# A change to a kernel

A Trainium2 kernel in raw Bass. Each change is traced through the code before it is run; then its result is given, and at the end why.

## The inputs

From the reference program:

~~~python
kernel_name = 'mk_adaln_d2_jaxref_r8_7cf5be'
~~~

The reference program's inputs, by name, type and shape:

~~~text
L0_attn_x: float32 [16, 256, 128]
L0_attn_w_q: float32 [128, 128]
L0_attn_w_k: float32 [128, 32]
L0_attn_w_v: float32 [128, 32]
L0_attn_w_o: float32 [128, 128]
L0_attn_norm_w: float32 [128]
L0_ffn_gate_w: float32 [128, 8]
L0_ffn_bias: float32 [8]
L0_ffn_up_w: float32 [8, 128, 512]
L0_ffn_up_b: float32 [8, 512]
L0_ffn_down_w: float32 [8, 512, 128]
L0_ffn_down_b: float32 [8, 128]
L0_ffn_sw_up: float32 [128, 512]
L0_ffn_sb_up: float32 [512]
L0_ffn_sw_down: float32 [512, 128]
L0_ffn_sb_down: float32 [128]
L0_c: float32 [16, 128]
L0_wmod: float32 [128, 768]
L1_attn_w_ln_z: float32 [128, 128]
L1_attn_b_ln_z: float32 [128]
L1_attn_w_dt: float32 [128, 128]
L1_attn_b_dt: float32 [128]
L1_attn_w_y: float32 [128, 128]
L1_attn_b_y: float32 [128]
L1_attn_w_yact: float32 [128, 128]
L1_attn_b_yact: float32 [128]
L1_attn_h0: float32 [128]
L1_attn_w_fc: float32 [512, 128]
L1_attn_b_fc: float32 [512]
L1_attn_w_fcact: float32 [512, 128]
L1_attn_b_fcact: float32 [512]
L1_attn_w_out: float32 [128, 512]
L1_attn_b_out: float32 [128]
L1_attn_g_sio: float32 [128]
L1_attn_g_ffn: float32 [128]
L1_ffn_W_r: float32 [128, 128]
L1_ffn_W_k: float32 [128, 128]
L1_ffn_W_v: float32 [128, 128]
L1_ffn_mu_r: float32 [128]
L1_ffn_mu_k: float32 [128]
L1_c: float32 [16, 128]
L1_wmod: float32 [128, 768]
~~~

## The kernel

This version passes the check below. Parts that the changes do not touch are left out, as marked.

~~~python
from contextlib import ExitStack
import numpy as np
import concourse.bass as bass
from concourse import mybir
F = mybir.dt.float32
R = mybir.dt.float32r
B16 = mybir.dt.bfloat16
ALU = mybir.AluOpType
ACT = mybir.ActivationFunctionType
AX = mybir.AxisListType
NB, S, D = 16, 256, 128
T = NB * S
CH = 512
NCH = T // CH
# ... lines 15 to 21 stand in the diff
S_CEN = 144 + 2 * NT
NSEL = S_CEN + 128
def constants():
    c = np.zeros((128, NCONST), np.float32)
    c[:, C_ID:C_ID + 128] = np.eye(128)
    c[:, C_MEAN:C_MEAN + 128] = 1.0 / 128
    i = np.arange(8)
    theta = np.power(np.float32(10000.0), (np.float32(-2.0) * (i // 2).astype(np.float32) / np.float32(8)))
    ang = np.arange(S, dtype=np.float32)[:, None] * theta[None, :].astype(np.float32)
    rf = np.cos(ang) + np.sin(ang) * np.where(np.arange(S) % 2 == 0, -1.0, 1.0)[:, None].astype(np.float32)
    for j in range(4):
        for k in range(3):
            c[32 * j + 8 * k:32 * j + 8 * k + 8, C_RF:C_RF + S] = rf.T
        c[32 * j + 16:32 * j + 24, C_QM] = -1.0
        c[32 * j + 8:32 * j + 16, C_KM] = -1.0
        c[32 * j:32 * j + 32, C_BM + j] = 1.0
        c[32 * j + 24:32 * j + 26, C_ON + j] = 1.0
    c[:, C_L:C_L + 64] = (np.arange(8)[None, :] < np.arange(8)[:, None]).reshape(1, 64)
    c[:, C_EPS + 0] = 1e-5
    c[:, C_EPS + 1] = 1.1920929e-07
    c[:, C_EPS + 2] = 1e-6
    sel = np.zeros((128, NSEL), np.float32)
    sel[:, S_UT:S_UT + 128] = (np.arange(128)[:, None] < np.arange(128)[None, :]) / 128.0
    sel[:, S_KE:S_KE + 8] = CAP * np.arange(8)
    sel[:, S_TH:S_TH + 8] = CH * np.arange(8)
    sel[:, S_IT:S_IT + NT] = np.arange(NT)
    sel[:, S_RT:S_RT + NT] = CH * np.arange(NT)
    sel[:, S_CEN:S_CEN + 128] = np.eye(128) - 1.0 / 128
    m = np.zeros((128, 128 + 512 + 512), np.float32)
    m[:, 0:128] = np.eye(128)
    q = np.arange(128)
    m[:, 128:640] = np.tile(np.where(q[None, :] > q[:, None], NEG, 0.0), (1, 4))
# ... lines 54 to 59 stand in the diff
    "rms_var": ("PE", 0.86, None), "rms_rs": ("ACT", 0.7, "rsqrt"), "rms_norm": ("DVE", 0.8, None), "zd": ("PE", 1.72, None), "rec": ("ACT", 2.1, "sigmoid"),
    "scan": ("DVE", 2.2, None), "yam": ("PE", 0.86, None), "ya": ("ACT", 0.7, "silu"), "ym": ("PE", 0.86, None),
    "y": ("DVE", 0.8, None), "hy": ("POOL", 1.45, None), "fam": ("PE", 0.86, None), "fm": ("PE", 0.86, None),
    "fa": ("ACT", 0.7, "silu"), "f": ("DVE", 0.8, None), "mom": ("PE", 0.86, None), "mo": ("DVE", 2.6, None),
    "mix0": ("POOL", 1.9, None), "mix1": ("DVE", 2.1, None), "km": ("PE", 0.86, None), "rm": ("PE", 0.86, None),
    "kact": ("ACT", 1.3, None), "ract": ("ACT", 0.7, "sigmoid"), "v1m": ("PE", 0.86, None), "mix5": ("DVE", 1.0, None),
    "ux": ("POOL", 1.4, None), "om": ("PE", 0.46, None), "yo": ("ACT", 0.6, None), "store": ("SP", 0.1, None),
}
HOP, SWITCH = 0.15, 1.3
class Ring:
    def __init__(self, ids, ends=None):
        self.ids, self.n = list(ids), 0
        self.ends = dict(ends or {})
    def take(self, end):
        k = self.ids[self.n % len(self.ids)]
        self.n += 1
# ... lines 76 to 84 stand in the diff
        self.steps, self.count, self.nth, self.slot, self.prior = [], {}, {}, {}, {}
    def put(self, stage, *key):
        self.count[stage] = self.nth[(stage, *key)] = self.count.get(stage, 0) + 1
        self.steps.append((stage, *key))
    def take(self, ring, what, *key, end):
        self.slot[(what, *key)], self.prior[(what, *key)] = ring.take(end)
def pipeline(gens, depth):
    gens, live = list(gens), []
    while gens or live:
        if gens and len(live) < depth:
            live.append(gens.pop(0))
        for g in list(live):
            if next(g, 1) == 1:
                live.remove(g)
def arrange(P, jobs, done):
    free, table, live = {}, None, []
    for rank, job in jobs:
        live.append([rank, job, 0.0, next(job)])
    while live:
        best = None
        for x in live:
            _, _, ready, (stage, key, takes, after) = x
            engine, held, wants = HELD[stage]
            if any((s, *k) not in done for s, *k in after):
                continue
            start = max([ready, free.get(engine, 0.0)] + [done[(s, *k)] + HOP for s, *k in after])
            gone = False
            for n, (ring, *_) in enumerate(takes):
                k, when = ring.free(done)
                if k is None or sum(r is ring for r, *_ in takes) > 1 and n and len(ring.ids) < 2:
                    gone = True
                    break
                start = max(start, when + HOP)
            if gone:
                continue
            switch = SWITCH if wants and table != wants else 0.0
            score = start + switch
            if best is None or score < best[0]:
                best = (score, x, start + switch + held)
        assert best, [x[3][0:2] for x in live]
        _, x, end = best
        stage, key, takes, _ = x[3]
        engine, held, wants = HELD[stage]
        for ring, what, wkey, ends in takes:
            k, _ = ring.free(done)
            P.slot[(what, *wkey)], P.prior[(what, *wkey)] = k, ring.ends.get(k, ())
            ring.ends[k] = (ends,)
        P.put(stage, *key)
        done[(stage, *key)] = free[engine] = end
        if stage == "gather":
            done[(stage, *key)] = end = end + 2.5
        table = wants or table
        x[2] = end + HOP
        x[3] = next(x[1], None)
        if x[3] is None:
            live.remove(x)
def weave(pairs):
    live = [[g, k, 0] for g, k in pairs]
    total = max(k for _, k, _ in live)
    for i in range(total):
        for x in live:
            while x[0] is not None and x[2] * total <= i * x[1]:
                x[2] += 1
                if next(x[0], 1) == 1:
                    x[0] = None
    for x in live:
        if x[0] is not None:
            for _ in x[0]:
                pass
SIGNALS = {
# ... lines 155 to 165 left out
    "rw_tp": "rows", "rw": "rows", "xt_tp": "xt", "xs": "xt", "up": "up", "gelu": "up", "down": "down", "ev": "ev",
    "cmb": "cmb", "fin": "fin1", "fin_bk": "fin2", "moe_x": "fin3", "cen": "lc",
# ... lines 168 to 170 left out
    "fa_mm": "fam", "fa": "fa", "f_mm": "fm", "hf": "f", "mo_mm": "mom", "mo": "mo", "l1_x": "mo",
# ... lines 172 to 174 left out
def schedule():
    P = Plan()
    put, take = P.put, P.take
    R0 = Ring(range(8))
    XC, SQ, RS_ = Ring(range(6)), Ring(range(4)), Ring(range(4))
# ... lines 180 to 194 left out
    def layernorm(c, s, ring, hold=True):
        take(ring, "ln_mean", c, s, end=("xc", c, s))
        take(XC, "xc", c, s, end=("h", c, s))
        put("ln_mean", c, s)
        yield
        take(SQ, "sq", c, s, end=("var", c, s))
# ... lines 201 to 206 left out
        take(RS_, "rs", c, s, end=("normed", c, s))
# ... lines 208 to 214 left out
    def rmsnorm(c, s, ring, hold=True):
        take(SQ, "rsq", c, s, end=("rvar", c, s))
# ... lines 217 to 222 left out
        take(RS_, "rrs", c, s, end=("xn", c, s))
# ... lines 224 to 233 left out
    pipeline([modulation()] + [first(c) for c in range(NCH)], NCH + 1)
    put("wq")
    XC, SQ, RS_ = (Ring(range(n), {k: r.ends[k] for k in range(n)}) for r, n in ((XC, 4), (SQ, 2), (RS_, 2)))
    RR = Ring([0, 1, 6], R0.ends)
    RV = Ring([7], R0.ends)
    RE = Ring([0, 1], {n: R0.ends[2 + 2 * n] + R0.ends[3 + 2 * n] for n in range(2)})
    LDT = Ring(range(2))
# ... lines 241 to 321 left out
    def stage1(b):
        if b < NB:
            if b == 0:
                projs[0] = project(0)
            if b % 2 == 0:
                yield from projs.pop(b // 2)
            put("spread", b)
            yield
            yield from maxima(b)
            if b % 2 and b + 1 < NB:
                projs[(b + 1) // 2] = p = project((b + 1) // 2)
                for _ in range(3):
                    next(p)
                    yield
    for _ in stage1(0):
        pass
    for b in range(NB + 1):
        weave([(stage1(b + 1), 20), (combine(b - 1) if b > 0 else iter(()), 8), (attend(b) if b < NB else iter(()), 6),
               (norm_route(b), 13)])
    ends = {**R0.ends, **{k: RR.ends[k] for k in (0, 1, 6)}, 7: RV.ends[7]}
    for n in range(2):
# ... lines 343 to 349 stand in the diff
        yield from dispatch(NCH - 1, RX)
        put("plan_tiles")
        yield
        put("plan_bias")
        for t in range(NF):
            put("fetch", t)
        yield
        put("plan_rows")
        yield
    def turn_weights():
        for n in range(6):
            take(RX, "tw", n, end=("tw_hi", n))
            put("tw", n)
            yield
            yield
    side = last_chunk()
    blocks = [(*u, k) for u in units for k in range(4)]
# ... lines 367 to 373 stand in the diff
            take(RU, "up", kind, u, k, end=("gelu", kind, u, k))
            take(GF, "gf", kind, u, k, end=("down", kind, u, k))
            put("up", kind, u, k)
            if kind == "s" and k == 1:
# ... lines 378 to 385 stand in the diff
        if n >= LAG:
            kind, u, k = blocks[n - LAG]
            if k == 0:
                take(RD, "down", kind, u, end=("ev", kind, u))
            put("down", kind, u, k)
            if k == 3:
                put("ev", kind, u)
                if kind == "t":
                    put("store_rows", u)
# ... lines 395 to 404 stand in the diff
        yield stage("lc", c, s, takes=[(BK, "lc", (c, s), ("normed", c, s))])
        yield stage("ln_sq", c, s, takes=[(SQ, "sq", (c, s), ("var", c, s))])
        yield stage("ln_var", c, s, takes=[(BK, "ln_var", (c, s), ("rs", c, s))])
        yield stage("ln_rs", c, s, takes=[(RS_, "rs", (c, s), ("normed", c, s))])
        yield stage("ln_norm", c, s, takes=[(XC, "xc", (c, s), ("h", c, s))])
        yield stage("ln_mod", c, s)
    def rmsnorm1(c, s):
        yield stage("rms_sq", c, s, takes=[(SQ, "rsq", (c, s), ("rvar", c, s))])
        yield stage("rms_var", c, s, takes=[(BK, "rms_var", (c, s), ("rrs", c, s))])
# ... lines 414 to 421 stand in the diff
        yield from layernorm1(c, "a1")
        yield from rmsnorm1(c, "g")
        yield stage("zd", c, takes=[(BK, "z", (c,), ("z", c)), (BK, "d", (c,), ("A", c))])
        yield stage("rec", c, takes=[(SZ, "sz", (c,), ("Bz", c)), (SD, "sd", (c,), ("Bz", c)), (AA, "A", (c,), ("hs", c))])
        yield stage("scan", c, takes=[(BZ, "Bz", (c,), ("y_mm", c))])
        yield stage("ym", c, takes=[(BK, "y_bk", (c,), ("y", c))])
        yield stage("y", c, takes=[(SD, "y", (c,), ("hy", c))], after=[("ya", c)])
        yield stage("hy", c)
        yield from rmsnorm1(c, "h")
    def gate1(c):
        yield stage("yam", c, takes=[(BK, "ya_bk", (c,), ("ya", c))], after=[("rms_norm", c, "g")])
# ... lines 433 to 439 stand in the diff
                    after=[("mom", c, k - 1)] if k else [])
    def channel(c):
        yield stage("mo", c, after=[("mom", c, 3)])
        yield from layernorm1(c, "f1")
        yield stage("mix0", c, takes=[(SZ, "mr", (c,), ("r_mm", c)), (SD, "mk", (c,), ("k_mm", c))])
        yield stage("mix1", c)
        yield stage("km", c, takes=[(BK, "k_bk", (c,), ("k_act", c))])
        yield stage("kact", c, takes=[(KK, "kk", (c,), ("v1_mm", c))])
        yield stage("v1m", c, takes=[(BK, "v1", (c,), ("u", c))])
        yield stage("mix5", c, takes=[(UT, "ut", (c,), ("o_tp", c))], after=[("ract", c)])
        yield stage("ux", c)
        yield stage("om", c, takes=[(BK, "o_bk", (c,), ("yo", c))])
        yield stage("yo", c, takes=[(YO, "yo", (c,), ("yo", c))])
        yield stage("store", c)
# ... lines 454 to 461 stand in the diff
    def __init__(self, eng):
        self.eng, self.seen = eng, {}
    def wait_ge(self, sem, value):
        if self.seen.get(id(sem), 0) < value:
            self.eng.wait_ge(sem, value)
            self.seen[id(sem)] = value
def build(nc, i, out):
    ctx = ExitStack()
    with ctx:
        program(nc, i, out, ctx)
ROWS = [("L0_attn_norm_w", 1), ("L0_ffn_down_b", 8), ("L0_ffn_sb_down", 1), ("L0_ffn_up_b", 32),
        ("L0_ffn_sb_up", 4), ("L1_attn_b_ln_z", 1), ("L1_attn_b_dt", 1), ("L1_attn_b_y", 1),
        ("L1_attn_b_yact", 1), ("L1_attn_h0", 1), ("L1_attn_b_fc", 4), ("L1_attn_b_fcact", 4),
        ("L1_attn_b_out", 1), ("L1_attn_g_sio", 1), ("L1_attn_g_ffn", 1), ("L1_ffn_mu_r", 1),
        ("L1_ffn_mu_k", 1)]
PLACE, NROW = {}, 0
for _name, _k in ROWS:
    PLACE[_name] = NROW
    NROW += _k
TURN = ((0, 2), (2, 4), (6, 1), (7, 4), (11, 4), (15, 4))
NAMES = ["L1_attn_w_ln_z", "L1_attn_w_dt", "L1_attn_w_y", "L1_attn_w_yact", "L1_ffn_W_r", "L1_ffn_W_k", "L1_ffn_W_v"]
def program(nc, i, out, ctx):
    P = schedule()
    slot, prior = P.slot, P.prior
    sems = {n: ctx.enter_context(nc.semaphore("s_" + n)) for n in SIGNALS}
    def at(signal, *key):
        return sems[signal], P.nth[(SIGNALS[signal], *key)]
    def sem(name):
        return ctx.enter_context(nc.semaphore(name))
    ld_const, ld_c, ld_self, ld_wqkv, ld_masks, ld_wo, ld_gate, ld_rows_act = (
        sem("ld_" + n) for n in ("const", "c", "self", "wqkv", "masks", "wo", "gate", "rows_act"))
    ld_rows_pool = sem("ld_rows_pool")
# ... lines 494 to 500 stand in the diff
    XD = nc.dram_tensor("expert_rows", (E * CAP, D), F, kind="Internal").ap()
    YD = nc.dram_tensor("expert_out", (NT * CH, D), F, kind="Internal").ap()
    part, moe = ExitStack(), ExitStack()
    def sb(name, shape, dt=F, where=None):
        return (where or ctx).enter_context(nc.sbuf_tensor(name, shape, dt))
    PS = ctx.enter_context(nc.psum_tensor("PS", [128, 4096], F))
    def bank(*use):
        k = slot[use]
        return PS[:, 512 * k:512 * k + 512]
    X = sb("X", [128, T])
    H = sb("H", [128, NB, S + 2])
    XN = sb("XN", [128, T])
    CT = sb("CT", [128, NCONST])
    ident = CT[:, C_ID:C_ID + 128]
    mean = CT[:, C_MEAN:C_MEAN + 128]
    SEL = sb("SEL", [128, NSEL])
    upper, ebase, steps512 = SEL[:, S_UT:S_UT + 128], SEL[:, S_KE:S_KE + 8], SEL[:, S_TH:S_TH + 8]
    centre, tile_no, tile_row = SEL[:, S_CEN:S_CEN + 128], SEL[:, S_IT:S_IT + NT], SEL[:, S_RT:S_RT + NT]
    five = sb("five", [128, 5 * CH])
    ZT, SU, SDN, HT0, HT1 = five_ = [five[:, CH * k:CH * k + CH] for k in range(5)]
    SDN = SDN.rearrange("p (k h) -> p k h", k=4)
    HT = [a.rearrange("p (k d) -> p k d", k=4) for a in (HT0, HT1)]
    MASK, SL, MS = sb("MASK", [128, NCH, 4, 8]), sb("SL", [128, NCH, 4, 8]), sb("MS", [128, 4, 8])
    WS = sb("WS", [128, NCH, 4, 9])
    IU, IG = sb("IU", [128, NCH, 2, 4], mybir.dt.uint32), sb("IG", [128, 2, NCH * 4], mybir.dt.uint32)
    W01 = sb("W01", [128, 2, NCH * 4])
    RUN, m1, s1 = sb("RUN", [128, NCH, 8]), sb("m1", [128, 4]), sb("s1", [128, 4])
# ... lines 528 to 535 left out
    keep = [[sb(f"{n}{k}", [128, CH]) for k in range(m)] for n, m in (("xc", 4), ("sq", 2), ("rs", 2))]
    PT0 = [sb(f"PA{k}", [128, 4, 4, S], where=part) for k in range(2)]
    xin = PT0[1][:, :, :, :].rearrange("p a b n -> p (a b n)").rearrange("p (a k d) -> p a k d", a=NCH, k=4)
# ... lines 539 to 553 left out
    ldt = [sb(f"qt{k}", [128, CH], where=part) for k in range(2)]
    ldh = [sb(f"qr{k}", [128, CH], R, where=part) for k in range(2)]
    QS = [sb(f"QS{k}", [128, 4, CH], R, where=part) for k in range(2)]
    QM = [sb(f"QM{k}", [128, 4, S], R, where=part) for k in range(2)]
    KZ = [sb(f"KZ{k}", [128, 4, S], R, where=part) for k in range(2)]
    KS = sb("KS", [128, CH], R, where=part)
    MX = [sb(f"MX{k}", [128, 2, 4, 4], where=part) for k in range(2)]
    MH = [sb(f"MH{k}", [128, 2, 4, 4], R, where=part) for k in range(2)]
    MP = sb("MP", [128, 2, 4, 4, 32], where=part)
    PT1 = [sb(f"PB{k}", [128, 4, 4, 128], where=part) for k in range(2)]
    OT = sb("OT", [128, 4, S], where=part)
    pre_b = PT1[1][:, :, :, :].rearrange("p j g n -> p (j g n)")
    pre_o = OT[:, :, :].rearrange("p g n -> p (g n)")
    scr_pre = [a + b for a, b in zip(keep, ([pre_b[:, CH * k:CH * k + CH] for k in (0, 1)], [pre_b[:, CH * k:CH * k + CH] for k in (2, 3)],
                                            [pre_o[:, CH * k:CH * k + CH] for k in (0, 1)]))]
    SN = [sb(f"SN{k}", [128, 128], where=part) for k in range(2)]
    RC = [sb(f"RC{k}", [128, 16], where=part) for k in range(2)]
    ST = sb("ST", [128, S], where=part)
    rf2 = CT[:, C_RF:C_RF + S].unsqueeze(1).to_broadcast([128, 2, S])
    SCALE = 1.0 / float(np.sqrt(np.float32(8)))
    part.close()
    outn = [sb(f"on{k}", [128, 4, 128]) for k in range(2)]
    WL = sb("WL", [128, 19, 128])
# ... lines 577 to 590 stand in the diff
    LE, OH, PL = sb("LE", [128, NT, 9], where=moe), sb("OH", [128, NT, 8], where=moe), sb("PL", [128, NT, 8], where=moe)
    pt = [sb(f"pt{k}", [128, NT], where=moe) for k in range(2)]
    UP = sb("UP", [128, NT, 4, 8], where=moe)
    UB = sb("UB", [128, NT, 4], where=moe)
    R3 = [sb(f"R3_{k}", [128, NCH * 4, 8], where=moe) for k in range(2)]
# ... lines 596 to 605 stand in the diff
    od = out.rearrange("b s d -> (b s) d").rearrange("(c k p) d -> c p k d", k=4, p=128)
    def scratch(s):
        return {"a0": scr_pre, "q": scr_pre, "f0": keep}.get(s, scr_l1 if s in ("h", "f1") else None)
    def xc_of(c, s):
        return (scratch(s) or scr_l1)[0][slot["xc", c, s]][:, :]
    def sq_of(what, c, s):
        return (scratch(s) or scr_l1)[1][slot[what, c, s]][:, :]
    def rs_of(what, c, s):
        return (scratch(s) or scr_l1)[2][slot[what, c, s]][:, :]
    def col(n):
        return CT[:, n:n + 1]
    def vec(name, k=0):
        return V[:, PLACE[name] + k:PLACE[name] + k + 1]
    def mod(l, k, b):
        return MOD[:, l, k, b:b + 1]
    def hc(c):
        return H[:, 2 * c:2 * c + 2, 1:S + 1]
    def hb(b):
        return H[:, b, 1:S + 1]
    def two(ap):
        return ap.rearrange("p (a n) -> p a n", a=2)
    def chunk(a, c):
        return a[:, CH * c:CH * c + CH]
    def shared(c):
        return chunk(XN, c).rearrange("p (k d) -> p k d", k=4)
    def prologue_done():
        return at("xn", NCH - 1, "q")
    def x_ready(c, s):
        return {"a0": ("x_in", c), "f0": ("att_x", 2 * c + 1), "a1": ("moe_x", c), "f1": ("l1_x", c)}[s]
# ... lines 635 to 640 stand in the diff
            w.wait_ge(*at("silu", l))
            w.wait_ge(ld_const, 16)
            for e in prior["silu_t", l]:
                w.wait_ge(*at(*e))
            pe.transpose(bank("silu_t", l)[:, 0:16], sg[:, l, 1, :], ident[0:16, 0:16]).then_inc(sems["silu_tp"], 1)
        def modmm(l):
            w.wait_ge(*at("silu_T", l))
            w.wait_ge(ld_wmod[l], 16)
            for e in prior["modmm", l]:
                w.wait_ge(*at(*e))
            for k in range(6):
                m = pe.matmul(bank("modmm", l)[:, 16 * k:16 * k + 16], wmod[:, l, 128 * k:128 * k + 128], scT[:, l, :],
                              start=True, stop=True)
            m.then_inc(sems["mod_mm"], 1)
        def vecs():
            w.wait_ge(ld_rows_act, 16 * len(ROWS[::3]))
            w.wait_ge(ld_rows_pool, 16 * (len(ROWS) - len(ROWS[::3])))
# ... lines 658 to 809 left out
        def rows(c):
            w.wait_ge(*at("wst", c))
            w.wait_ge(zeroed, 5)
            for e in prior["rows", c]:
                w.wait_ge(*at(*e))
            for k in range(4):
                m = pe.transpose(bank("rows", c)[0:9, 128 * k:128 * k + 128], WS[:, c, k, :], ident)
            m.then_inc(sems["rw_tp"], 1)
        def xt(t):
            w.wait_ge(ld_t[t % NF], 48 * (t // NF + 1))
            for e in prior["xt", t]:
                w.wait_ge(*at(*e))
            for k in range(4):
                m = pe.transpose(bank("xt", t)[:, 128 * k:128 * k + 128], XT[t % NF][:, k, :], ident)
            m.then_inc(sems["xt_tp"], 1)
        def up(kind, u, k):
            bk, f = bank("up", kind, u, k), slice(128 * k, 128 * k + 128)
            for e in prior["up", kind, u, k]:
                w.wait_ge(*at(*e))
            if kind == "s":
                w.wait_ge(*at("h", u, "f0"))
                w.wait_ge(ld_shared, 64)
                pe.matmul(two(bk), SU[:, f], hc(u), start=True, stop=True).then_inc(sems["up"], 1)
            else:
                w.wait_ge(*at("xs", u))
                pe.matmul(bk, WU[u % NF][:, f], XS[slot["xs", u]][:, :], start=True, stop=True).then_inc(sems["up"], 1)
        def down(kind, u, k):
            bk, g = bank("down", kind, u), GF[slot["gf", kind, u, k]]
            wd = SDN if kind == "s" else WD[u % NF]
            w.wait_ge(*at("gelu", kind, u, k))
            for e in prior["down", kind, u]:
                w.wait_ge(*at(*e))
            for t in range(4):
                b = slice(128 * t, 128 * t + 128)
                m = pe.matmul(bk[:, b], g[:, b], wd[:, k, :], start=(k == 0 and t == 0),
                              stop=(k == 3 and t == 3 and kind == "t"))
            if kind == "s" and k == 3:
                w.wait_ge(*at("rw", u))
                for t in range(4):
                    b = slice(128 * t, 128 * t + 128)
                    m = pe.matmul(bk[:, b], WT[slot["wts", u]][:, b], DB[:, :], start=False, stop=(t == 3))
            m.then_inc(sems["down"], 1)
# ... lines 852 to 858 left out
        def tw(n):
# ... lines 860 to 862 left out
            for k in range(kn):
                w.wait_ge(ld_w1, 16 * (sum(m for _, m in TURN[:3]) + 3))
# ... lines 865 to 899 left out
        def mom(c, k):
            w.wait_ge(*at("hf", c, k))
# ... lines 902 to 904 left out
            pe.matmul(bank("mo", c), WL[:, 15 + k, :], hf[slot["hf", c, k]][:, :], start=(k == 0), stop=(k == 3)
# ... lines 906 to 931 left out
        do = {"silu_t": silu_t, "modmm": modmm, "vecs": vecs, "load": load, "ln_mean": ln_mean, "ln_var": ln_var,
              "rms_var": rms_var, "pj": pj, "pj_v": pj_v, "mx": mx, "qm": qm, "at": attend, "pv": pv, "nrm": nrm, "st": st,
              "wo": wo_, "rt_mm": rt_mm, "ht": ht, "dp": dp, "rows": rows, "xt": xt, "up": up, "down": down, "fin2": fin2, "tw": tw,
              "lc": lc, "zd": zd, "yam": yam, "ym": ym, "fam": fam, "fm": fm, "mom": mom, "km": km, "rm": rm, "v1m": v1m, "om": om}
        for stage, *key in P.steps:
            if stage in do:
                do[stage](*key)
    def vector(dve):
        w = Waits(dve)
        done = [0]
        def own(ins):
            done[0] += 1
            ins.then_inc(own_dve, 1)
            return own_dve, done[0]
# ... lines 946 to 955 left out
        def modmm(l):
# ... lines 957 to 963 left out
            for n, k in enumerate((2, 5)):
# ... lines 965 to 1083 left out
        def rt_tie(c):
            gt, ge = GT[:, :, :, :], GE[:, :, :, :]
            low = CT[:, C_L:C_L + 64].rearrange("p (a b) -> p a b", a=8).unsqueeze(1).to_broadcast([128, 4, 8, 8])
            w.wait_ge(own_dve, done[0])
# ... lines 1088 to 1090 left out
        def rt_rank(c):
            w.wait_ge(own_dve, done[0])
# ... lines 1093 to 1097 left out
        def rt_sum(c):
            w.wait_ge(own_dve, done[0])
# ... lines 1100 to 1123 left out
        def plan_tiles():
            n, cnt, first, off, step = (a[:, :] for a in p8)
            w.wait_ge(*at("dp_ix", NCH - 1))
# ... lines 1127 to 1130 left out
            t = own(dve.tensor_tensor(n, RUN[:, NCH - 1], ebase, ALU.subtract))
# ... lines 1132 to 1139 left out
            dve.tensor_scalar(step[:, 1:8], cnt[:, 0:7], -float(CH), float(CAP), ALU.mult, ALU.add)
# ... lines 1141 to 1143 left out
            own(dve.scalar_tensor_tensor(off, first, -float(CH), ebase, ALU.mult, ALU.add))
            t = own(dve.tensor_tensor(LE[:, :, 0:8], first.unsqueeze(1).to_broadcast([128, NT, 8]),
                                      tile_no.unsqueeze(2).to_broadcast([128, NT, 8]), ALU.is_le))
            w.wait_ge(*t)
            own(dve.tensor_reduce(pt[0][:, :], LE[:, :, 0:8], AX.X, ALU.add))
            t = own(dve.tensor_tensor(PL[:, :, :], LE[:, :, 0:8], step.unsqueeze(1).to_broadcast([128, NT, 8]), ALU.mult))
# ... lines 1150 to 1155 left out
            dve.tensor_scalar(EI[:, 1, :], pt[1][:, :], float(E * CAP - CH), None, ALU.min).then_inc(sems["pl_ei"], 1)
        def plan_bias():
            o = PLACE["L0_ffn_up_b"]
            ub = V[:, o:o + 32].rearrange("p (e k) -> p k e", k=4).unsqueeze(1).to_broadcast([128, NT, 4, 8])
# ... lines 1160 to 1162 left out
            t = own(dve.tensor_tensor(UP[:, :, :, :], OH[:, :, :].unsqueeze(2).to_broadcast([128, NT, 4, 8]), ub, ALU.mult))
            w.wait_ge(*t)
            dve.tensor_reduce(UB[:, :, :], UP[:, :, :, :], AX.X, ALU.add).then_inc(sems["pl_ub"], 1)
        def plan_rows():
# ... lines 1167 to 1169 left out
            w.wait_ge(own_dve, done[0])
            t = own(dve.tensor_tensor(a, sl, off.unsqueeze(1).to_broadcast([128, NCH * 4, 8]), ALU.subtract))
# ... lines 1172 to 1179 left out
            t = own(dve.tensor_tensor(b, a, hi32[:, :].unsqueeze(2).to_broadcast([128, NCH * 4, 8]), ALU.is_equal))
# ... lines 1181 to 1185 left out
            t = own(dve.tensor_reduce(sum32[:, :], ws, AX.X, ALU.add))
            w.wait_ge(*t)
            dve.tensor_tensor(W01[:, 1, :], sum32[:, :], W01[:, 0, :], ALU.subtract).then_inc(sems["pl_w"], 1)
        def xt(t):
            w.wait_ge(*at("xt_tp", t))
            w.wait_ge(*at(*att_done))
            for e in prior["xs", t]:
                w.wait_ge(*at(*e))
            dve.tensor_copy(XS[slot["xs", t]][:, :], bank("xt", t)).then_inc(sems["xs"], 1)
        def ev(kind, u):
            w.wait_ge(*at("down", kind, u, 3))
            if kind == "s":
                w.wait_ge(*at("v_mm", u))
                w.wait_ge(*at("pj_mm", u, 4))
                dve.tensor_copy(chunk(XN, u), bank("down", kind, u)).then_inc(sems["ev"], 1)
                return
            if u >= 3:
# ... lines 1203 to 1210 stand in the diff
                for k in range(4):
                    m = dve.scalar_tensor_tensor(sh[:, k, :], g[n][:, k, :], W01[:, n, 4 * c + k:4 * c + k + 1], sh[:, k, :],
                                                 ALU.mult, ALU.add)
                    if k == 3 and n == 0:
                        t = own(m)
                        w.wait_ge(*t)
            m.then_inc(sems["cmb"], 1)
        def fin1(c):
            m, v = mab[:, c % 2, :], shared(c)
            w.wait_ge(*at("cmb", c))
            if c > 1:
                w.wait_ge(*at("fin", c - 2))
            t = own(dve.tensor_reduce(m, v, AX.X, ALU.max, apply_absolute_value=True))
            w.wait_ge(*t)
            t = own(dve.tensor_scalar(m, m, 0.1, 1e-6, ALU.mult, ALU.add))
            w.wait_ge(*t)
            t = own(dve.reciprocal(m, m))
# ... lines 1228 to 1259 left out
        def f_(c, k):
            w.wait_ge(*at("f_mm", c, k))
            w.wait_ge(*at("fa", c, k))
            for e in prior["hf", c, k]:
                w.wait_ge(*at(*e))
            dve.scalar_tensor_tensor(hf[slot["hf", c, k]][:, :], bank("f_bk", c, k), vec("L1_attn_b_fc", k), fa[slot["fa", c, k]][:, :],
                                     ALU.add, ALU.mult).then_inc(sems["hf"], 1)
# ... lines 1267 to 1293 left out
        do = {"silu": silu, "silu_t": silu_t, "modmm": modmm, "vecs": vecs, "ln_mean": ln_mean, "ln_norm": ln_norm,
              "rms_norm": rms_norm, "pj": pj, "pj_low": pj_low, "spread": spread, "mx": mx, "mh": mh, "qm": qm, "nrm": nrm,
              "wo": wo_, "rt_mm": rt_mm, "rt_cmp": rt_cmp, "rt_tie": rt_tie, "rt_rank": rt_rank, "rt_sum": rt_sum,
              "rt_out": rt_out, "dp": dp, "plan_tiles": plan_tiles, "plan_bias": plan_bias, "plan_rows": plan_rows, "xt": xt, "ev": ev,
              "cmb": cmb, "fin1": fin1,
              "fin3": fin3, "scan": scan, "y": y, "f": f_, "mo": mo, "mix1": mix1, "mix5": mix5}
        for stage, *key in P.steps:
            if stage in do:
                do[stage](*key)
    def scalar(act):
        w = Waits(act)
        for n, (name, k) in enumerate(ROWS):
# ... lines 1306 to 1349 left out
        def attend(b, u):
# ... lines 1351 to 1357 left out
            if b == 1:
                w.wait_ge(*at("x_tp", NCH - 1))
# ... lines 1360 to 1382 left out
        def ht(c):
            w.wait_ge(*at("ht_tp", c))
            if c > 1:
                w.wait_ge(scattered[c % 2], 128 * (c // 2))
            act.activation(HT[c % 2].rearrange("p k d -> p (k d)"), bank("ht", c), ACT.Copy).then_inc(sems["ht"], 1)
        def rows(c):
            w.wait_ge(*at("rw_tp", c))
            w.wait_ge(*at(*att_done))
            for e in prior["wts", c]:
                w.wait_ge(*at(*e))
            act.activation(WT[slot["wts", c]][:, :], bank("rows", c)[0:9, :], ACT.Copy).then_inc(sems["rw"], 1)
        def up(kind, u, k):
            bias = vec("L0_ffn_sb_up", k) if kind == "s" else UB[:, u, k:k + 1]
            w.wait_ge(*at("up", kind, u, k))
            w.wait_ge(*at("vec"))
            w.wait_ge(*at(*att_done))
            if kind == "t":
                w.wait_ge(*at("pl_ub"))
            for e in prior["gf", kind, u, k]:
                w.wait_ge(*at(*e))
            act.activation(GF[slot["gf", kind, u, k]][:, :], bank("up", kind, u, k), ACT.Gelu, bias=bias).then_inc(sems["gelu"], 1)
# ... lines 1404 to 1425 left out
        def fa_(c, k):
            w.wait_ge(*at("fa_mm", c, k))
            for e in prior["fa", c, k]:
                w.wait_ge(*at(*e))
            act.activation(fa[slot["fa", c, k]][:, :], bank("fa_bk", c, k), ACT.Silu, bias=vec("L1_attn_b_fcact", k)
                           ).then_inc(sems["fa"], 1)
        def kact(c):
# ... lines 1433 to 1436 left out
            own_value = P.nth["kact", c]
# ... lines 1438 to 1453 left out
        do = {"silu": silu, "load": load, "ln_sq": ln_sq, "ln_rs": ln_rs, "rms_sq": rms_sq, "rms_rs": rms_rs, "pj": pj,
              "pj_v": pj_v, "at": attend, "ot": ot, "st": st, "rt_sig": rt_sig, "ht": ht, "rows": rows, "up": up,
              "tw": tw, "rec": rec, "ya": ya, "fa": fa_, "kact": kact, "ract": ract, "yo": yo_}
        for stage, *key in P.steps:
            if stage in do:
                do[stage](*key)
# ... lines 1460 to 1466 left out
    def gpsimd(pool):
        w = Waits(pool)
        for n, (name, k) in enumerate(ROWS):
# ... lines 1470 to 1502 left out
            pool.memset(MP[:, :, :, :, :], 0.0).then_inc(zeroed, 1)
        def spread(b):
            w.wait_ge(*at("low", b // 2, 4))
            if b > 1:
                w.wait_ge(*at("at_mm", b - 2, 5))
            for j in range(2, 4):
                m = pool.tensor_scalar(KZ[b % 2][:, j, :], KS[:, S * (b % 2):S * (b % 2) + S].bitcast(F), col(C_BM + j),
                                       col(C_ON + j), ALU.mult, ALU.add)
            m.then_inc(sems["kz_p"], 1)
        def scatter(c, k):
            w.wait_ge(*at("dp_ix", c))
            w.wait_ge(*at("ht", c))
            w.wait_ge(zero_rows, 16 * 16)
            for n in range(2):
                pool.indirect_dma_start(out=XD[:, :], out_offset=bass.IndirectOffsetOnAxis(ap=IU[:, c, n, k:k + 1], axis=0),
                                        in_=HT[c % 2][:, k, :], in_offset=None).then_inc(scattered[c % 2], 16)
        def gather(c):
# ... lines 1520 to 1530 stand in the diff
            pool.tensor_tensor(hc(c), hc(c), two(sd[slot["y", c]]), ALU.add).then_inc(sems["hy"], 1)
        def mix0(c):
            xp = H[:, 2 * c:2 * c + 2, 0:S]
            w.wait_ge(*at("h", c, "f1"))
            w.wait_ge(*at("vec2"))
            for e in prior["mr", c]:
                w.wait_ge(*at(*e))
            pool.tensor_scalar(two(sz[slot["mr", c]]), xp, omr, 0.0, ALU.mult, ALU.add)
            for e in prior["mk", c]:
                w.wait_ge(*at(*e))
            pool.tensor_scalar(two(sd[slot["mk", c]]), xp, omk, 0.0, ALU.mult, ALU.add).then_inc(sems["mix0"], 1)
        def ux(c):
            u = ut[slot["ut", c]][:, :]
            w.wait_ge(*at("u", c))
            pool.tensor_tensor(u, chunk(X, c), u, ALU.add).then_inc(sems["ux"], 1)
        do = {"ln_mod": ln_mod, "wq": wq, "spread": spread, "scatter": scatter, "gather": gather,
              "hy": hy, "mix0": mix0, "ux": ux}
        for stage, *key in P.steps:
            if stage in do:
                do[stage](*key)
    def sync(sp):
# ... lines 1552 to 1564 left out
        for c in range(4, NCH):
# ... lines 1566 to 1572 left out
        for n in range(16):
            sp.dma_start(XD[2048 * n:2048 * n + 2048].rearrange("(p a r) d -> p a (r d)", a=4, r=4),
                         ZT[:, :].unsqueeze(1).to_broadcast([128, 4, CH])).then_inc(zero_rows, 16)
        sp.dma_start(SU[:, :], i["L0_ffn_sw_up"]).then_inc(ld_shared, 16)
        sp.dma_start(SDN[:, :, :], i["L0_ffn_sw_down"].rearrange("(k p) h -> p k h", p=128)).then_inc(ld_shared, 16)
        def plan_tiles():
            w.wait_ge(*at(*att_done))
            sp.dma_start(DB[0:8, :], i["L0_ffn_down_b"]).then_inc(ld_shared, 16)
            sp.dma_start(DB[8:9, :], i["L0_ffn_sb_down"].rearrange("(a p) -> a p", p=128)).then_inc(ld_shared, 16)
        def fetch(t):
            k = t % NF
            w.wait_ge(*at(*att_done))
            w.wait_ge(*at("pl_ei"))
            if t >= NF:
                w.wait_ge(*at("down", "t", t - NF, 3))
            ex = sp.value_load(EI[0:1, 0, t:t + 1], min_val=0, max_val=E - 1)
            row = sp.value_load(EI[0:1, 1, t:t + 1], min_val=0, max_val=E * CAP - CH)
# ... lines 1590 to 1592 left out
            for n in range(2):
                w.wait_ge(scattered[n], 64 * NCH)
            sp.dma_start(XT[k][:, :, :], XD[bass.ds(row, CH), :].rearrange("(p k) d -> p k d", k=4)).then_inc(ld_t[k], 16)
        def store_rows(t):
            w.wait_ge(*at("ev", "t", t))
            sp.dma_start(YD[CH * t:CH * t + CH, :].rearrange("(p k) d -> p (k d)", k=4), YT[t % 3][:, :]
                         ).then_inc(rows_out[t % 3], 16)
# ... lines 1600 to 1615 left out
        for stage, *key in P.steps:
            if stage in do:
                do[stage](*key)
        for k in range(3):
            sp.wait_ge(stored[k], 16 * sum(slot["yo", c] == k for c in range(NCH)))
# ... lines 1621 to 1632 left out
def kernel(**inputs):
# ... lines 1634 to 1643 left out
    for name, a in given.items():
        arrays["in_" + name] = a
        args[name] = nc.dram_tensor("in_" + name, a.shape, mybir.dt.from_np(a.dtype), kind="ExternalInput").ap()
    out = nc.dram_tensor("out_0", (NB, S, D), F, kind="ExternalOutput").ap()
# ... lines 1648 to 1650 left out
~~~

## The check

Each version is built for the chip and then run in the instruction-level simulator with its race detector on. The run must end, and the outputs must be finite and agree with the reference within bounds. A version can fail by a data race, a semaphore race, a deadlock, NaN or inf, wrong values, a read of memory that it has not written, or a refusal by the build. The simulator fills memory that was never written with NaN and refuses most reads of bytes that still belong to an earlier tile.

## Change 1, to the kernel above

~~~diff
--- before.py
+++ after.py
@@ -15,7 +15,7 @@
 E, FF = 8, 512
 NEG = -1.0e38
 NT = (2 * T) // CH + E - 1
-LAG, NF, CAP = 3, 3, T
+NS, LAG, NF, CAP, GB = 5, 3, 3, T, 6
 C_ID, C_MEAN, C_RF, C_L, C_QM, C_KM, C_BM, C_ON, C_EPS = 0, 128, 256, 512, 576, 577, 578, 582, 586
 NCONST = 590
 S_UT, S_KE, S_TH, S_IT, S_RT = 0, 128, 136, 144, 144 + NT
@@ -54,6 +54,7 @@
     m[:, 640:1152] = np.tile(np.where(q[None, :] < q[:, None], NEG, 0.0), (1, 4))
     return c, m, sel
 HELD = {
+    "up": ("PE", 0.9, None), "rows": ("PE", 0.45, None), "down": ("PE", 0.45, None), "ev": ("DVE", 0.7, None),
     "gather": ("POOL", 10.2, None), "cmb": ("DVE", 2.3, None), "fin1": ("DVE", 2.3, None), "fin2": ("PE", 0.5, None),
     "fin3": ("DVE", 1.0, None), "lc": ("PE", 0.86, None), "ln_sq": ("ACT", 0.65, None), "ln_var": ("PE", 0.86, None),
     "ln_rs": ("ACT", 0.7, "rsqrt"), "ln_norm": ("DVE", 0.7, None), "ln_mod": ("POOL", 1.3, None), "rms_sq": ("ACT", 0.65, None),
@@ -76,9 +77,11 @@
         prior, self.ends[k] = self.ends.get(k, ()), (end,)
         return k, prior
     def free(self, done):
-        at = [(max([done.get((SIGNALS[s], *key), -1.0) for s, *key in self.ends.get(k, ())], default=0.0), n, k)
-              for n, k in enumerate(self.ids)]
-        at = [x for x in at if x[0] >= 0.0]
+        at = []
+        for n, k in enumerate(self.ids):
+            ends = [done.get((SIGNALS[s], *key)) for s, *key in self.ends.get(k, ())]
+            if None not in ends:
+                at.append((max(ends, default=0.0), n, k))
         return (min(at)[2], min(at)[0]) if at else (None, None)
 class Plan:
     def __init__(self):
@@ -343,7 +346,7 @@
         ends[2 + 2 * n] = ends[3 + 2 * n] = RE.ends[n]
     RU, RD, RX = Ring(range(4), ends), Ring(range(4, 6), ends), Ring(range(6, 8), ends)
     GF, WTS, XS = Ring(range(6)), Ring(range(2)), Ring(range(2))
-    units = [("s", c) for c in range(NCH)] + [("t", t) for t in range(NT)]
+    units = [("s", c) for c in range(NS)] + [("t", t) for t in range(NT)]
     def last_chunk():
         yield from layernorm(NCH - 1, "f0", RX, False)
         yield from route(NCH - 1, RX)
@@ -367,7 +370,7 @@
     for n in range(len(blocks) + LAG):
         if n < len(blocks):
             kind, u, k = blocks[n]
-            if (kind, u, k) == ("s", NCH - 1, 0):
+            if (kind, u, k) == ("s", NS - 1, 0):
                 for _ in side:
                     pass
                 side = turn_weights()
@@ -378,8 +381,8 @@
                 take(WTS, "wts", u, end=("down", "s", u, 3))
                 take(RX, "rows", u, end=("rw", u))
                 put("rows", u)
-            if k == 2 and (u if kind == "t" else u - NCH) + 1 in range(NT):
-                t = (u if kind == "t" else u - NCH) + 1
+            if k == 2 and (u if kind == "t" else u - NS) + 1 in range(NT):
+                t = (u if kind == "t" else u - NS) + 1
                 take(RX, "xt", t, end=("xs", t))
                 take(XS, "xs", t, end=("up", "t", t, 3))
                 put("xt", t)
@@ -395,10 +398,14 @@
                     if u + NF < NT:
                         put("fetch", u + NF)
         next(side, 1)
-    BK = Ring(range(8), {**RU.ends, **RD.ends, **RX.ends})
+        if n < 4 * NS:
+            next(side, 1)
+    BK = Ring(range(8), {k: r.ends[k] for r in (RU, RD, RX) for k in r.ids})
     t_moe = (("moe_x", 0),)
-    XC, SQ, RS_ = (Ring(range(n), {**r.ends, n - 1: t_moe, n - 2: t_moe}) for r, n in ((XC, 6), (SQ, 4), (RS_, 4)))
-    SZ, SD, AA, BZ, HF, FA, KK, RA, UT, YO, ON = (Ring(range(n)) for n in (4, 4, 3, 3, 6, 6, 3, 3, 2, 3, 2))
+    t_shared = t_moe + tuple(("down", "s", c, 3) for c in range(NS, NCH))
+    XC, SQ, RS_ = (Ring(range(n), {**r.ends, n - 1: t_shared, n - 2: t_shared}) for r, n in ((XC, 6), (SQ, 4), (RS_, 4)))
+    GOT = Ring(range(GB))
+    SZ, SD, AA, BZ, HF, KK, RA, UT, YO, ON = (Ring(range(n)) for n in (4, 4, 3, 3, 6, 3, 3, 2, 3, 2))
     def stage(name, *key, takes=(), after=()):
         return name, key, [(ring, what, wkey, end) for ring, what, wkey, end in takes], list(after)
     def layernorm1(c, s):
@@ -414,8 +421,8 @@
         yield stage("rms_rs", c, s, takes=[(RS_, "rrs", (c, s), ("xn", c, s))])
         yield stage("rms_norm", c, s)
     def mixer(c):
-        yield stage("gather", c)
-        yield stage("cmb", c)
+        yield stage("gather", c, takes=[(GOT, "got", (c,), ("cmb", c))])
+        yield stage("cmb", c, after=[("ev", "s", c)])
         yield stage("fin1", c, takes=[(ON, "on", (c,), ("fin_bk", c))])
         yield stage("fin2", c, takes=[(BK, "fin2", (c,), ("moe_x", c))])
         yield stage("fin3", c)
@@ -433,7 +440,7 @@
         yield stage("ya", c, takes=[(SZ, "ya", (c,), ("y", c))])
     def hidden(c, k):
         yield stage("fam", c, k, takes=[(BK, "fa_bk", (c, k), ("fa", c, k))], after=[("rms_norm", c, "h")])
-        yield stage("fa", c, k, takes=[(FA, "fa", (c, k), ("hf", c, k))])
+        yield stage("fa", c, k, takes=[(GF, "fa", (c, k), ("hf", c, k))])
         yield stage("fm", c, k, takes=[(BK, "f_bk", (c, k), ("hf", c, k))])
         yield stage("f", c, k, takes=[(HF, "hf", (c, k), ("mo_mm", c, k))])
         yield stage("mom", c, k, takes=[(BK, "mo", (c,), ("mo", c))] if k == 0 else [],
@@ -454,8 +461,21 @@
     def receive(c):
         yield stage("rm", c, takes=[(BK, "r_bk", (c,), ("r_act", c))], after=[("mix1", c)])
         yield stage("ract", c, takes=[(RA, "rr", (c,), ("u", c))])
+    def late():
+        blocks = [(c, k) for c in range(NS, NCH) for k in range(4)]
+        for n in range(len(blocks) + LAG):
+            if n < len(blocks):
+                c, k = blocks[n]
+                yield stage("up", "s", c, k, takes=[(BK, "up", ("s", c, k), ("gelu", "s", c, k)), (GF, "gf", ("s", c, k), ("down", "s", c, k))])
+                if k == 1:
+                    yield stage("rows", c, takes=[(BK, "rows", (c,), ("rw", c)), (WTS, "wts", (c,), ("down", "s", c, 3))])
+            if n >= LAG:
+                c, k = blocks[n - LAG]
+                yield stage("down", "s", c, k, takes=[(BK, "down", ("s", c), ("ev", "s", c))] if k == 0 else [])
+    def late_out(c):
+        yield stage("ev", "s", c, after=[("down", "s", c, 3)])
     done = {(s, *key): 0.0 for s, *key in P.steps}
-    arrange(P, [(c, job) for c in range(NCH) for job in (mixer(c), gate1(c), hidden(c, 0), hidden(c, 1), hidden(c, 2), hidden(c, 3),
+    arrange(P, [(0, late())] + [(c, late_out(c)) for c in range(NS, NCH)] + [(c, job) for c in range(NCH) for job in (mixer(c), gate1(c), hidden(c, 0), hidden(c, 1), hidden(c, 2), hidden(c, 3),
                                                         channel(c), receive(c))], done)
     return P
 class Waits:
@@ -494,7 +514,7 @@
     ld_x = [sem(f"ld_x{c}") for c in range(NCH)]
     ld_wmod = [sem(f"ld_wmod{l}") for l in range(2)]
     ld_shared, zero_rows, ld_t = sem("ld_shared"), sem("zero_rows"), [sem(f"ld_t{k}") for k in range(NF)]
-    scattered, rows_out, gathered = ([sem(f"{n}{k}") for k in range(m)] for n, m in (("scattered", 2), ("rows_out", 3), ("gathered", NCH)))
+    scattered, rows_out, gathered = ([sem(f"{n}{k}") for k in range(m)] for n, m in (("scattered", 2), ("rows_out", 3), ("gathered", GB)))
     ld_w1 = sem("ld_w1")
     stored = [sem(f"stored{k}") for k in range(3)]
     zeroed, own_dve, own_act = sem("zeroed"), sem("own_dve"), sem("own_act")
@@ -577,14 +597,14 @@
     gates = sb("gates", [128, 8 * CH])
     win = gates[:, 0:19 * 128].rearrange("p (k d) -> p k d", k=19)
     mab = sb("mab", [128, 2, 4])
+    GF = [sb(f"GF{k}", [128, CH]) for k in range(6)]
+    WT = [sb(f"WT{k}", [9, CH]) for k in range(2)]
+    DB = sb("DB", [9, 128])
     WU = [sb(f"WU{k}", [128, FF], where=moe) for k in range(NF)]
     WD = [sb(f"WD{k}", [128, 4, 128], where=moe) for k in range(NF)]
     XT = [sb(f"XT{k}", [128, 4, 128], where=moe) for k in range(NF)]
     XS = [sb(f"XS{k}", [128, CH], where=moe) for k in range(2)]
-    GF = [sb(f"GF{k}", [128, CH], where=moe) for k in range(6)]
     YT = [sb(f"YT{k}", [128, CH], where=moe) for k in range(3)]
-    WT = [sb(f"WT{k}", [9, CH], where=moe) for k in range(2)]
-    DB = sb("DB", [9, 128], where=moe)
     EI = sb("EI", [128, 2, NT], mybir.dt.int32, moe)
     p8 = [sb(f"p8_{k}", [128, 8], where=moe) for k in range(5)]
     p64 = [sb(f"p64_{k}", [128, 8, 8], where=moe) for k in range(2)]
@@ -596,10 +616,10 @@
     hi32, sum32 = (sb(n, [128, NCH * 4], where=moe) for n in ("hi32", "sum32"))
     moe.close()
     scr_l1 = [a + b for a, b in zip(keep, (five_[0:2], five_[2:4], [five_[4], sb("lrs1", [128, CH])]))]
-    got = [[sb(f"got{c}_{n}", [128, 4, 128]) for n in range(2)] for c in range(NCH)]
+    got = [[sb(f"got{c}_{n}", [128, 4, 128]) for n in range(2)] for c in range(GB)]
     sz, sd = ([gates[:, CH * k:CH * k + CH] for k in range(o, o + 4)] for o in (0, 4))
     aa, bz, kk, rr = ([sb(f"{n}{k}", [128, CH]) for k in range(3)] for n in ("aa", "bz", "kk", "rr"))
-    hf, fa = ([sb(f"{n}{k}", [128, CH]) for k in range(6)] for n in ("hf", "fa"))
+    hf, fa = [sb(f"hf{k}", [128, CH]) for k in range(6)], GF
     ut = [sb(f"ut{k}", [128, CH]) for k in range(2)]
     yo = [sb(f"yo{k}", [128, CH]) for k in range(3)]
     wl = {n: WL[:, k, :] for k, n in enumerate(NAMES)}
@@ -635,6 +655,9 @@
     def h_ready(c, s):
         return {"q": ("h", c, "a0"), "g": ("h", c, "a1"), "h": ("hy", c)}[s]
     att_done = ("att_x", NB - 1)
+    def got_ready(c):
+        b = slot["got", c]
+        return gathered[b], 128 * sum(slot["got", a] == b for a in range(NCH) if P.nth["gather", a] <= P.nth["gather", c])
     def tensor(pe):
         w = Waits(pe)
         def silu_t(l):
@@ -1203,8 +1226,8 @@
                 w.wait_ge(rows_out[u % 3], 16 * (u // 3))
             dve.tensor_copy(YT[u % 3][:, :], bank("down", kind, u)).then_inc(sems["ev"], 1)
         def cmb(c):
-            sh, g = shared(c), got[c]
-            w.wait_ge(gathered[c], 128)
+            sh, g = shared(c), got[slot["got", c]]
+            w.wait_ge(*got_ready(c))
             w.wait_ge(*at("pl_w"))
             w.wait_ge(*at("ev", "s", c))
             for n in range(2):
@@ -1520,11 +1543,14 @@
             for k in range(3):
                 w.wait_ge(rows_out[k], 16 * len(range(k, NT, 3)))
             w.wait_ge(*at("pl_ix"))
+            b = slot["got", c]
+            for e in prior["got", c]:
+                w.wait_ge(*at(*e))
             for n in range(2):
                 for k in range(4):
-                    pool.indirect_dma_start(out=got[c][n][:, k, :], out_offset=None, in_=YD[:, :],
+                    pool.indirect_dma_start(out=got[b][n][:, k, :], out_offset=None, in_=YD[:, :],
                                             in_offset=bass.IndirectOffsetOnAxis(ap=IG[:, n, 4 * c + k:4 * c + k + 1], axis=0)
-                                            ).then_inc(gathered[c], 16)
+                                            ).then_inc(gathered[b], 16)
         def hy(c):
             w.wait_ge(*at("y", c))
             w.wait_ge(*at("h", c, "a1"))
~~~

### Trace

1. Hunks in order:
   - Constants `NS=5` and `GB=6`.
   - `HELD` gains `up`, `rows`, `down`, `ev`.
   - `Ring.free` now needs every end in `done`.
   - `units` has five shared chunks; the drain and `xt` triggers move to `NS`; `side` steps twice while `n < 20`.
   - `BK` takes each ring's own ends; `t_shared`, `GOT` added; ring `FA` dropped in favour of `GF`.
   - `gather` takes `GOT`, and `cmb` follows `ev`.
   - `late()` and `late_out(c)` run shared chunks 5 to 7 inside `arrange`.
   - `gathered` has six semaphores.
   - `GF`, `WT`, `DB` leave the `moe` stack.
   - `got` has six pairs; `fa` is `GF`.
   - `got_ready` is new, and `cmb` uses it.

2. Space. `GF` (12 KiB), `WT` (4 KiB) and `DB` (512 bytes) move ahead of `WU` but stay in the same total, so `EI` and what follows keep their addresses while `moe` is open. After `moe.close()`, 16.5 KiB stays held, while `got` falls from 32 to 24 KiB and `fa` saves 12. The net is 3.5 KiB less.

3. Do the moved tensors overwrite attention data? They sit past `part.close()`, so they may lie on its bytes. `up` and `rows` on ScalarE both hold `w.wait_ge(*at(*att_done))`, and the SP `plan_tiles` waits for the same before loading `DB`. `WU` and `XT` shift upward, with `fetch` waiting for `att_done`; `xt` does so for `XS`. `YT` is written by VectorE after `xt` has taken that wait. Each writer is held.

4. What lies under the new layer-1 buffers? `lrs1` takes 0 to 2 KiB (on `WU0`) and `got` 2 to 26 KiB, over the rest of `WU`, then `WD`, `XT`, `XS` and part of `YT` (22 to 28 KiB). `gather` waits for all three `rows_out` totals; each store follows `ev t`, which follows `down t`, so all those reads are over. `aa` and later tensors are reached only through `cmb`, which also waits for `pl_w`. `lrs1` is slot 3 of `RS_`, held by `moe_x 0`. Covered.

5. Late chunks still read `SU` (`five[1]`), `SDN` (`five[2]`) and `H`. In layer 1, `SU` is `XC` slot 5 and `SDN` is `SQ` slot 2. Both are initialised with `t_shared`, containing `("down","s",5..7,3)`. With the new `free`, a slot whose ends are partly unscheduled is skipped; the old `max` would have accepted it as soon as one end was done. The prior then carries four waits. The last `down` follows every gelu, which follows every `up`, so both weights are dead by then.

6. `H` of chunk 5: could `ln_mod` for `a1` overwrite it before the late `up`? That step comes after `fin3`, `fin1`, `cmb`; and `cmb` has `after=[("ev","s",c)]` plus the runtime `at("ev","s",c)`. `ev` follows `down k=3`. `XN` chunk 5 is written by that same `ev` before `cmb` reads it. Ordered.

7. Keys. `late` takes `("up",s,c,k)`, `("gf",s,c,k)`, `("rows",c)`, `("wts",c)`, `("down",s,c)`; the engine code reads exactly these in `bank("up", kind, u, k)`, `slot["gf", kind, u, k]`, `bank("rows", c)`, `slot["wts", u]`, `bank("down", kind, u)`. `up`, `down` and the ScalarE gelu loop over their `prior`. In `late`, `rows 5` is put at trip 1 (k=1), `down 5,0` at trip 3, `down 5,3` at trip 6, so `at("rw", 5)` is earlier. The last trip, n=14, puts `down 7,3`. `down` has a whole bank to itself, with one `start` at k=0, t=0, which clears the bank's bits; the other columns then overwrite, as the Trainium skill's PSUM page describes.

8. `fa` on `GF`: the ends are `("hf",c,k)` or `("down",...)`, and `fa_` waits for `prior["fa",c,k]`. A late gelu and a `fa` write share one ring, so no slot has two owners.

9. `got` ring. Gathers 0 to 5 use slots 0 to 5, threshold 128 (eight DMAs of 16). Gather 6 takes a slot whose `cmb` is scheduled and, at run time, waits for `prior["got",6]`, that `cmb`. That `cmb` had waited for the full 128, so increments towards 256 start only afterwards. `got_ready(6)` counts two uses: 256, the full total, so no partial count is trusted.

10. Order. `fin1` waits for `at("fin", c - 2)`, so would a reordered chunk hang VectorE? Gathers tie at the Pool's free time and strict `score < best[0]` keeps list order; they are at least 10.2 apart. `late` needs about 18 units of PE time (12×1.35 + 3×0.45), done well before gather 5 at about 60. So `cmb` stays ascending. Every `arrange` step is put only after its ends, so its waits point backwards.

11. `BK` now reads `RU.ends` for 0 to 3, `RD.ends` for 4 and 5, `RX.ends` for 6 and 7. The old merge let `RX`'s stale copies win for banks 0 to 5; the new form names the true last users. `zd` takes two banks while the check tests for one; `late` adds about two held banks early, when few mixers are live, so eight suffice on this count.

12. The doubled `side` pace changes how `last_chunk`'s `RX` takes interleave with `rows`, in a ring of two. If a side step held both banks across a yield, `rows` would wait on a later step. `layernorm`, `route` and `dispatch` bodies are mostly left out. `ln_mean` shows a take followed by its put before the yield. The drain comes at n=16 (`("s",4,0)`), before `xt 0` at n=18 and after all three first fetches. `turn_weights` then gets over 90 trips, enough for its twelve yields.

13. `ld_shared` still totals 64 from four DMAs, and SP's part needs only `att_done`.

14. No fault was found in the printed lines. The riskiest new access is layer-1 scratch written over `SU`/`SDN` while late chunks use them, closed by `t_shared` and the stricter `free`. The remaining doubt is the `RX` interleaving of step 12, which would appear as a deadlock. The forecast is a pass.

Verdict before the run: it passes the check (chance of passing: 79 in 100).

### Result

The version passed the check. It also gave the right result on a Trainium2 chip.

## Why change 1 passed

A near version failed with a data race:

~~~text
PsumBankConflict: PSUM bank conflict (core 0): PE WRITE(PS) and the earlier DVE READ(PS) both use PSUM bank 4, partitions 0-31, and nothing orders them: the earlier instruction is DVE instruction #786 and engine PE is only synchronized with DVE instructions through #785.
Prior Instruction I-5505 : DVE TensorCopy wait:S[rows_out0]>=112 out=[dt.float32@YT0_set:[[512, 128], [1, 512]]] in=[dt.float32@PS_set+2048:[[4096, 128], [1, 512]]]  update:S[s_ev]++1
[cut]
~~~

From that version to this one:

~~~diff
--- before.py
+++ after.py
@@ -401,5 +401,5 @@
         if n < 4 * NS:
             next(side, 1)
-    BK = Ring(range(8), {**RU.ends, **RD.ends, **RX.ends})
+    BK = Ring(range(8), {k: r.ends[k] for r in (RU, RD, RX) for k in r.ids})
     t_moe = (("moe_x", 0),)
     t_shared = t_moe + tuple(("down", "s", c, 3) for c in range(NS, NCH))
~~~

Five shared chunks stay in the old loop; chunks 5 to 7 now run through `late()`, whose `up` and `down` take PSUM banks from `BK` before any gather result holds PE back. `BK` must therefore inherit each bank's true last reader.

`RU`, `RD` and `RX` each copy the whole `ends` dict. In `{**RU.ends, **RD.ends, **RX.ends}` the stale copies in `RX` overwrite the entries for banks 0 to 5. The passing line, `{k: r.ends[k] for r in (RU, RD, RX) for k in r.ids}`, takes each bank from the ring that used it.

The message fits. `rows_out0>=112` is `16 * (u // 3)` with u = 21, and `PS_set+2048` is bank 4. With 5 + 23 units alternating over banks 4 and 5, `ev t 21` reads bank 4. Its end was lost, so the PE writer had no wait on it. The cut message does not name that writer; likely it is `up s 5 3`, the fifth bank take in `late()`. Banks 0 to 3 were spared because `down` had already waited for their gelu.

The kernel before the change had the same merge, but its first `BK` user, `fin2`, follows `cmb`, whose gather waits for all `rows_out`, hence every tile `ev`.

The rule comes from the message; the Trainium skill's PSUM page also makes such a collision a hardware error. The near version on a chip: not run.

The trace in hindsight. Step 11 decided it: it saw that "`RX`'s stale copies win for banks 0 to 5" and that the new form names the true last users, which is exactly the near version's fault. It did not follow this to the reader, `ev t 21` in bank 4, and step 14 ranked the `SU`/`SDN` reuse as riskier. Step 12 rested on the left-out `route` and `dispatch` bodies, and step 11's "eight suffice on this count" was an estimate; the pass settles both, no deadlock having appeared. Recounted: 3.5 KiB saved, 17.55 units of PE time for `late`, 99 loop trips from n = 16, and thresholds 128 and 256 all hold.

To carry over. When work is moved ahead of a dependency that used to order everything, check that a ring rebuilt from merged rings inherits each slot's last user from the ring that owned it, since a dict merge lets stale copies win.
